# A change to a kernel

A Trainium2 kernel in Tile. Each change is traced through the code before it is run; then its result is given, and at the end why.

## The inputs

The reference program's inputs, by name, type and shape:

~~~text
x: float32 [4, 256, 256]
ctx_512: float32 [4, 64, 64]
g_xattn: float32 [4]
g_ffn: float32 [4]
L0_xattn_Wq: float32 [2048, 256]
L0_xattn_w_kc_q: float32 [16, 128, 192]
L0_xattn_w_kc_kv: float32 [16, 128, 64]
L0_xattn_W_qr: float32 [16, 192, 64]
L0_xattn_W_kr: float32 [16, 64, 64]
L0_xattn_Wo: float32 [256, 2048]
L0_ffn_gate_w: float32 [16, 256]
L0_ffn_gate_b: float32 [16]
L0_ffn_w1: float32 [16, 176, 256]
L0_ffn_b1: float32 [16, 176]
L0_ffn_w2: float32 [16, 256, 176]
L0_ffn_b2: float32 [16, 256]
L0_ffn_w3: float32 [16, 176, 256]
L0_ffn_b3: float32 [16, 176]
L0_ffn_ws1: float32 [352, 256]
L0_ffn_bs1: float32 [352]
L0_ffn_ws2: float32 [256, 352]
L0_ffn_bs2: float32 [256]
L0_ffn_ws3: float32 [352, 256]
L0_ffn_bs3: float32 [352]
L1_xattn_Wq: float32 [2048, 256]
L1_xattn_w_kc_q: float32 [16, 128, 192]
L1_xattn_w_kc_kv: float32 [16, 128, 64]
L1_xattn_W_qr: float32 [16, 192, 64]
L1_xattn_W_kr: float32 [16, 64, 64]
L1_xattn_Wo: float32 [256, 2048]
L1_ffn_w1: float32 [1024, 256]
L1_ffn_b1: float32 [1024]
L1_ffn_w2: float32 [256, 1024]
L1_ffn_b2: float32 [256]
L2_xattn_Wq: float32 [256, 256]
L2_xattn_Wkv_expand: float32 [512, 64]
L2_xattn_Wout: float32 [256, 256]
L2_ffn_weight: float32 [256, 256]
L2_ffn_bias: float32 [256]
L3_xattn_Wq: float32 [256, 256]
L3_xattn_Wkv_expand: float32 [512, 64]
L3_xattn_Wout: float32 [256, 256]
L3_ffn_gate_w: float32 [256, 8]
L3_ffn_w_gate_up: float32 [8, 256, 1024]
L3_ffn_w_down: float32 [8, 512, 256]
L3_ffn_shared_gate_up: float32 [256, 1024]
L3_ffn_shared_down: float32 [512, 256]
~~~

## The kernel

This version passes the check below. Parts that the changes do not touch are left out, as marked.

~~~python
# ... lines 1 to 5 stand in the diff
from concourse import mybir
from concourse.masks import make_identity
from concourse._compat import with_exitstack
F32 = mybir.dt.float32
BF16 = mybir.dt.bfloat16
F16 = mybir.dt.float16
I32 = mybir.dt.int32
U32 = mybir.dt.uint32
AF = mybir.ActivationFunctionType
ALU = mybir.AluOpType
AX = mybir.AxisListType
P = 128
B, S, D = 4, 256, 256
T = B * S
NT = T // P
TH = 512
NG = T // TH
TPG = TH // P
L, DC = 64, 64
NH, DK, CQ, CQH, R = 16, 128, 192, 96, 64
NP = NH // 2
NQ = NH // 4
# ... lines 28 to 31 left out
ROUND = 12582912.0
# ... lines 33 to 38 left out
def _blocks(experts, keep):
    return (T * keep + experts * (P - 1)) // P
# ... lines 41 to 57 left out
def tile_flamingo(ctx: ExitStack, tc: tile.TileContext, a: dict, out: bass.AP):
    nc = tc.nc
    const = ctx.enter_context(tc.tile_pool(name="const", bufs=1))
    sb = ctx.enter_context(tc.tile_pool(name="sb", bufs=2))
    dram = ctx.enter_context(tc.tile_pool(name="dram", bufs=1, space=bass.MemoryType.DRAM))
    psum = ctx.enter_context(tc.tile_pool(name="psum", bufs=2, space=bass.MemoryType.PSUM))
    def ps_mm():
        return psum.tile([P, 512], F32, tag="mm", name="mm", bufs=4)
    def ps_wide():
        return psum.tile([P, 2, 512], F32, tag="wide", name="wide", bufs=2)
    def t4(shape, name, dtype=F32):
        return sb.tile(shape, dtype, tag="t4", name=name, bufs=6)
    def region(tag, cols, name):
        return sb.tile([P, cols], F32, tag=tag, name=name, bufs=1)
    class Carver:
        def __init__(self, *regions):
            self.left = list(regions)
        def __call__(self, shape, dtype=F32):
            n = int(np.prod(shape[1:]))
            words = n if dtype in (F32, I32) else (n + 1) // 2
            i = next(i for i, r in enumerate(self.left) if r.shape[1] >= words)
# ... lines 79 to 87 left out
    def small(shape, name, bufs=3, dtype=F32):
        return sb.tile(shape, dtype, tag=name, name=name, bufs=bufs)
# ... lines 90 to 105 left out
    ident = const.tile([P, P], F32, tag="ident", name="ident")
    make_identity(nc, ident)
    ones = const.tile([P, P], F32, tag="ones", name="ones")
# ... lines 109 to 128 left out
    block = take(NB0)
# ... lines 130 to 137 left out
    before = take(P, left16)
# ... lines 139 to 141 left out
    ident16 = const.tile([P, P], BF16, tag="ident16", name="ident16")
# ... lines 143 to 163 left out
    def head_attention(layer, quant):
        def pieces(w):
            made = whole(a[f"L{layer}_q_out"])(w)
# ... lines 167 to 187 left out
    at = [0, 0]
# ... lines 189 to 191 left out
            w = sb.tile([P, 2048], F32, tag="C", name=f"w_{name}", bufs=C_SLOTS)
# ... lines 193 to 197 left out
    def forward(n):
        for _ in range(min(n, len(waiting))):
            waiting.pop(0)[1]()
    def ready(name):
        while any(name == of for of, _ in waiting):
# ... lines 203 to 210 left out
        for name, parts, at, n in (("w13", P, 0, W0U), ("w2", R2, W0U, 2 * D)):
# ... lines 212 to 215 left out
    def load_experts3(lo, hi, after=None):
# ... lines 217 to 250 left out
    def prepare():
# ... lines 252 to 267 left out
        ps = ps_mm()
# ... lines 269 to 272 left out
        ps = ps_mm()
# ... lines 274 to 297 left out
        yield
    sums0 = [dram.tile([T + P, D], F32, tag=f"sums0{i}", name=f"sums0{i}") for i in range(2)]
    sums3 = [dram.tile([T + P, D], F32, tag="sums3", name="sums3")]
    def zeroed(rows, zeros):
        nc.sync.dma_start(out=rows.rearrange("(p r) d -> p (r d)", p=P), in_=zeros[:, : rows.shape[0] * D // P])
    def tiled(rows, layer):
        order = "(p t) d -> p t d" if layer == 0 else "(t p) d -> p t d"
        return rows[:T].rearrange(order, t=NT)
# ... lines 306 to 308 left out
    def layernorm(g, scalar=False):
        mv = small([P, TPG, 2], "mv")
        for i in range(TPG):
            st = small([P, 6], "st")
            nc.vector.bn_stats(st, x[g * TPG + i])
            nc.vector.bn_aggr(mv[:, i, :], st)
        rstd = small([P, TPG], "rstd")
        nc.scalar.activation(rstd, mv[:, :, 1], AF.Sqrt, bias=eps)
        nc.vector.reciprocal(rstd, rstd)
        xn = []
        if scalar:
            shift = small([P, TPG], "shift")
            nc.vector.scalar_tensor_tensor(shift, mv[:, :, 0], -1.0, rstd, ALU.mult, ALU.mult)
        for i in range(TPG):
            n = sb.tile([P, D], F32, tag="xn", name="xn", bufs=6)
            if scalar:
                nc.scalar.activation(n, x[g * TPG + i], AF.Identity, bias=shift[:, i : i + 1], scale=rstd[:, i : i + 1])
                xn.append(n)
                continue
            kept["normal"] = nc.vector.tensor_scalar(
                n, x[g * TPG + i], mv[:, i, 0:1], rstd[:, i : i + 1], ALU.subtract, ALU.mult
            )
            xn.append(n)
        return xn
    def transposed(tiles, dtype=F32):
        xT = sb.tile([P, 2, TH], dtype, tag="xT", name="xT", bufs=2)
        for c in range(2):
            ps = ps_mm()
            for i, n in enumerate(tiles):
                nc.tensor.transpose(ps[:, i * P : (i + 1) * P], n[:, c * P : (c + 1) * P], ident)
            evacuate(xT[:, c, :], ps)
        return xT
    def normalised():
        out = []
        for g in range(NG):
            xn = layernorm(g)
            out.append((transposed(xn), xn))
        return out
    def mm2(ps, w, xT):
        for c in range(2):
            nc.tensor.matmul(ps, w(c), xT[:, c, :], start=(c == 0), stop=(c == 1))
    def exponentials(e, src):
        groups, n = e.shape[1], e.shape[2]
        mx = sb.tile([P, 16], F32, tag="mx", name="mx", bufs=3)[:, :groups]
        nc.vector.tensor_reduce(mx, src, AX.X, ALU.max)
        nc.vector.tensor_tensor(e, src, mx.unsqueeze(2).to_broadcast([P, groups, n]), ALU.subtract)
        nc.scalar.activation(e, e, AF.Exp)
    def weights(e):
        groups, n = e.shape[1], e.shape[2]
        sm = sb.tile([P, 16], F32, tag="sm", name="sm", bufs=3)[:, :groups]
        nc.vector.tensor_reduce(sm, e, AX.X, ALU.add)
        nc.vector.reciprocal(sm, sm)
        nc.gpsimd.tensor_tensor(e, e, sm.unsqueeze(2).to_broadcast([P, groups, n]), ALU.mult)
# ... lines 362 to 364 left out
    def transposed_pairs(e):
        aT = t4([P, NP, P], "attnT")
        ev = e.rearrange("p h l -> p (h l)")
        for half in range(2):
            ps = ps_mm()
            for i in range(4):
                pr = half * 4 + i
                nc.tensor.transpose(ps[:, i * P : (i + 1) * P], ev[:, pr * P : (pr + 1) * P], ident)
# ... lines 373 to 379 stand in the diff
            next(beside, None)
            if i < NT:
                made[i] = scores(i)
            if i >= 3:
                gated_add(i - 3, outs.pop(i - 3)[:, :D], gate)
            if 1 <= i <= NT:
# ... lines 386 to 391 stand in the diff
            made = first(i)
            if pending is not None:
                second(i - 1, pending)
            pending = made
        second(n - 1, pending)
    def fold_scores0():
        wqk = region("wqk", 2048, "wqk0")
        wide = wqk[:, :1024].rearrange("p (f i s d) -> p f i s d", f=NQ, i=2, s=2)
# ... lines 400 to 402 left out
        for f2 in range(NQ // 2):
            wides = [ps_mm() for _ in range(2)]
            rests = [ps_mm() for _ in range(2)]
# ... lines 406 to 445 left out
    def fold_queries0(f):
        w = loaded[f"L0_qk{f}"]
        w_q = w[:, :1024].rearrange("k (h d) -> k h d", h=4)
        w_kc = w[:, 1024:1792].rearrange("k (h q) -> k h q", h=4)
        for c in range(2):
            for up in range(2):
                ps = ps_mm()
# ... lines 453 to 462 left out
                nc.scalar.copy(
# ... lines 464 to 471 left out
    def fold_output(w_kv, parts):
# ... lines 473 to 475 left out
        for part in parts:
            w_o, n, done = part()
# ... lines 478 to 508 left out
    def latent_attend(qcT, wvo, gate, swapped=False, beside=iter(())):
# ... lines 510 to 551 left out
    def attention0(gate):
        xT = [transposed(layernorm(0))]
# ... lines 554 to 600 left out
        def rest_to_latent(f):
            sums[f, 1] = [ps_mm() for _ in range(2)]
            qrs = [made.pop(6 * f + 2 + g) for g in range(NG)]
            for s in range(2):
                for g in range(NG):
# ... lines 606 to 617 left out
        def finished(f, g):
            for up, ps in enumerate(sums.pop((f, g))):
                last.append(nc.scalar.copy(qcT[g][:, 2 * f + up, :], ps))
        wide = None
        later = prepare()
        last: list = []
        output = fold_output(w_kv0, [lambda: (w_o0, NH, lambda: None)])
        for n in range(6 * NQ + 2):
            f, m = divmod(n, 6)
            if n == 2:
                xT.append(transposed(layernorm(1)))
            if f < NQ:
# ... lines 630 to 632 left out
                if m % 3 == 1 and f >= NQ - 2:
                    next(output)
# ... lines 635 to 642 left out
            if n >= 6:
                next(later, None)
        tanh = nc.scalar.activation(tg, gates, AF.Tanh)
        tc.add_manual_dep(
            tanh.ins,
            last[-1].ins.name,
            mybir.DependencyInfo(mybir.DependencyClass.NoSync, mybir.DependencyReason.SCHED_ONLY),
            reason="its table is that of the exponentials",
# ... lines 651 to 653 left out
        s2 = kept["s2"] = sb.tile([P, 768], F32, tag="hits", name="s2", bufs=1)
# ... lines 655 to 658 left out
        latent_attend(qcT, wvo, gate, swapped=True)
        load_experts0(14, 16)
    def fold1():
        w_qr = ready("L1_qr")[:CQH].rearrange("q (s h r) -> q s h r", s=2, h=NH)
        inner = t4([P, NP, DK], "inner")
        for h8 in range(2):
            w_kcT = ready(f"L1_qk{h8}")[:CQH].rearrange("q (h s k) -> q h s k", h=NP, s=2)
            ps = ps_mm()
# ... lines 667 to 679 stand in the diff
        used("L1_qr")
        w_kr = ready("L1_kv")[:, NH * DC : NH * DC + NP * DC].rearrange("r (i d) -> r i d", i=NP)
        folded = t4([DK, NP, 2, DC], "folded")
        pss = [ps_mm() for _ in range(2)]
        for i in range(NP):
            for j, ps in enumerate(pss):
                rows = slice(j * R, (j + 1) * R)
                nc.tensor.matmul(
                    ps[:, i * DC : (i + 1) * DC], inner[rows, i, :], w_kr[rows, i, :], start=True, stop=True
                )
        for j, ps in enumerate(pss):
            evacuate(folded[:, :, j, :], ps.rearrange("k (i d) -> k i d", i=NP))
        folded = folded.rearrange("k i j d -> k (i j) d")
        yield
        weff = region("weff", 2048, "weff").rearrange("p (c n) -> p c n", c=2)
        for h8 in range(2):
            w_q = ready(f"L1_wq{h8}").rearrange("k (h d) -> k h d", h=NP)
            for c in range(2):
                ps = ps_mm()
# ... lines 699 to 704 left out
                        stop=True,
                    )
                evacuate(weff[:, c, h8 * 512 : (h8 + 1) * 512], ps)
                if c:
                    used(f"L1_wq{h8}")
                yield
        wvo = yield from fold_output(ready("L1_kv")[:, : NH * DC], streamed("L1_wo", 2048, NP))
        used("L1_kv")
# ... lines 713 to 719 stand in the diff
            yield
            xT = transposed(xn)
            for pr in range(NP):
                ps = ps_mm()
                mm2(ps, lambda c: weff[:, c, pr * P : (pr + 1) * P], xT)
                evacuate(qcT[g][:, pr, :], ps)
                if pr % 4 == 3:
                    yield
        for _ in queries(0):
            pass
        latent_attend(qcT, wvo, gate, beside=zip_longest(queries(1), ternary))
        for _ in ternary:
            pass
    def keys_values(layer, kbd, vbd):
        kept[layer] = kbd, vbd = (
# ... lines 735 to 737 left out
        w_kv = loaded[f"L{layer}"][:DC, 1024:1536]
        nc.gpsimd.memset(vbd, 0.0)
        yield
        for half in range(2):
            ps = ps_mm()
            kT = ps[:, : B * L].rearrange("p (b l) -> p b l", b=B)
            nc.tensor.matmul(kT, w_kv[:, half * P : (half + 1) * P], ctxT[:, :, 0, :], start=True, stop=True)
            if layer == 3:
                for i in range(4):
                    nc.scalar.mul(kbd[:, half, :, i, :], kT, which[:, i : i + 1])
                yield
                continue
            for b in range(B):
                nc.vector.tensor_tensor(
                    kbd[:, half, b],
                    kT[:, b : b + 1, :].to_broadcast([P, 4, L]),
                    which.unsqueeze(2).to_broadcast([P, 4, L]),
                    ALU.mult,
                )
        for b in range(B):
            ps = ps_mm()
# ... lines 759 to 762 left out
            for j in range(2):
                rows = slice(j * L, (j + 1) * L)
                if layer == 3:
                    nc.scalar.copy(vbd[rows, b, :, j, :], psv[rows, :, j, :])
                else:
                    evacuate(vbd[rows, b, :, j, :], psv[rows, :, j, :])
            yield
    def attention23(layer, gate, beside):
        kbd, vbd = kept.pop(layer)
        w = loaded[f"L{layer}"]
# ... lines 773 to 775 left out
        def queries(g):
            xn = layernorm(g, layer == 3)
            yield
            xT = transposed(xn)
            yield
            pss = [ps_mm() for _ in range(2)]
            for half, ps in enumerate(pss):
                mm2(ps, lambda c: w_q[:, c, half * P : (half + 1) * P], xT)
            for half, ps in enumerate(pss):
                nc.scalar.mul(xT[:, half, :], ps, 0.25)
            qT.append(xT)
        for _ in queries(0):
            pass
        def scores(t):
            g, i = divmod(t, TPG)
# ... lines 791 to 840 left out
            cT = sb.tile([P, 2 * P], F32, tag="xn", name="ctxTok", bufs=6)
# ... lines 842 to 865 left out
        for _ in beside:
            pass
    def chosen(xT, w, n, keep, bias, gate, cut):
# ... lines 869 to 908 left out
        yield
        return gated, mask
    def placed(mask, n, keep, nb, stride, number, cut, keeping):
        repeated = t4([P, 1024], "repeated")
        places16 = repeated[:, :512].bitcast(F16).rearrange("p (q t) -> p q t", t=NT)
        blocks16 = repeated[:, 512:].bitcast(F16)[:, : nb * NT].rearrange("p (b t) -> p b t", t=NT)
        number16 = cut([P, NT], F16)
        nc.gpsimd.tensor_copy(places16, place.unsqueeze(2).to_broadcast([P, P, NT]))
        nc.gpsimd.tensor_copy(blocks16, block16[:, :nb].unsqueeze(2).to_broadcast([P, nb, NT]))
        nc.gpsimd.tensor_copy(number16, number)
        order = [cut([P, NT, 8 + n]) for _ in range(2)]
# ... lines 920 to 925 left out
        ps = ps_mm()
        pos_ps = ps[:, : (NT + 1) * n].rearrange("p (t e) -> p t e", e=n)
        nc.tensor.matmul(pos_ps, before, m16, start=True, stop=False)
        for j in range(1, NT + 1):
            nc.tensor.matmul(pos_ps[:, j:, :], ones16, m16[:, : NT + 1 - j, :], start=False, stop=(j == NT))
        step, at = 1, 0
        while step < n:
            a_, b_ = order[at], order[1 - at]
            nc.vector.tensor_tensor(b_[:, :, 8:], a_[:, :, 8:], a_[:, :, 8 - step : 8 - step + n], ALU.add)
            step, at = 2 * step, 1 - at
        rank = cut([P, NT, n])
        nc.vector.tensor_tensor(rank, order[at][:, :, 8:], mask, ALU.mult)
        yield
# ... lines 939 to 945 left out
        nc.vector.tensor_tensor(
            per[:, :, :8],
            pos[:, NT, :].unsqueeze(2).to_broadcast([P, n, 8]),
            full.unsqueeze(1).to_broadcast([P, n, 8]),
            ALU.is_gt,
        )
        nc.vector.tensor_reduce(nblocks, per[:, :, :8], AX.X, ALU.add)
        nc.vector.tensor_tensor(
            per, nblocks.unsqueeze(1).to_broadcast([P, n, n]), upto[:, :n, :n], ALU.mult
        )
        nc.vector.tensor_reduce(ends, per, AX.X, ALU.add)
        nc.vector.tensor_tensor(first, ends, nblocks, ALU.subtract)
        place_of = cut([P, NT, n])
        nc.vector.scalar_tensor_tensor(
            place_of, first.unsqueeze(1).to_broadcast([P, NT, n]), float(P), pos[:, :NT, :], ALU.mult, ALU.add
        )
        yield
        dest = cut([P, keep * NT])
        rank2, place2 = (v.rearrange("p t e -> p (t e)") for v in (rank, place_of))
        for k in range(keep):
            nc.vector.scalar_tensor_tensor(own[:, k, :], rank2, float(k + 1), place2, ALU.is_equal, ALU.mult)
        nc.vector.tensor_reduce(dest, own.rearrange("p k (t e) -> p (k t) e", e=n), AX.X, ALU.add)
# ... lines 968 to 971 left out
        nc.vector.tensor_scalar(blk, dest, (1.0 - P) / 2, 1.0 / P, ALU.add, ALU.mult)
        nc.vector.tensor_scalar(blk, blk, ROUND, None, ALU.add)
        nc.vector.tensor_scalar(each, blk, ROUND, None, ALU.subtract)
        nc.vector.scalar_tensor_tensor(
            off16.rearrange("p k t -> p (k t)"), each, -float(P), dest, ALU.mult, ALU.add
        )
        yield
        hit = [cut([P, P, NT], F16) for _ in range(2)]
        val = [cut([P, nb, NT], F16) for _ in range(2)]
        ps = ps_mm()
        src = ps[:, :nb]
        for k in range(keep):
# ... lines 984 to 990 stand in the diff
                    h[:, :, t],
                    v[:, :, t],
                    start=(k == 0 and t == 0),
                    stop=(k == keep - 1 and t == NT - 1),
                )
            yield
        none = cut([P, nb])
        scatter = keeping([P, nb], I32)
# ... lines 999 to 1005 stand in the diff
        used_blocks = keeping([1, 1], I32)
        nc.vector.tensor_copy(used_blocks, ends[0:1, n - 1 : n])
        over = nc.vector.tensor_tensor(
            passed,
            block[:, :nb].unsqueeze(2).to_broadcast([P, nb, n]),
            ends.unsqueeze(1).to_broadcast([P, nb, n]),
            ALU.is_ge,
        )
        behind(over, listed)
        nc.vector.tensor_reduce(expert, passed, AX.X, ALU.add)
        nc.vector.tensor_scalar(expert, expert, n - 1.0, None, ALU.min)
        nc.vector.tensor_scalar(offset, expert[0:1], float(stride), None, ALU.mult)
        return gather, scatter, expert, offset, used_blocks
    def stored(normal, layer, n):
        xd = dram.tile([T, D + n], F32, tag=f"xd{layer}", name=f"xd{layer}")
        for g, xn in enumerate(normal):
            for i, n in enumerate(xn):
                t = g * TPG + i
                nc.sync.dma_start(out=tiled(xd, layer)[:, t, :D], in_=n)
        return xd
    def with_weights(xd, layer, gated):
        nc.sync.dma_start(out=tiled(xd, layer)[:, :, D:], in_=gated)
    class Experts:
        def __init__(self, route, xd, n, nb, stride, width, chunk, sums, w, bias, hTs, between, rows, hot, room):
            self.gather, self.scatter, self.expert, self.offset, self.used = route
            self.xd, self.experts, self.nb, self.stride = xd, n, nb, stride
            self.width, self.chunk, self.n = width, chunk, width // chunk
            self.extra = 0 if bias is None else 1
            self.sums, self.w, self.bias, self.hTs = sums, w, bias, hTs
            self.between = between
            self.rows, self.hot, self.room = rows, hot, room
            self.held: list = []
            self.hits: dict = {}
            self.ring = [sb.tile([P, 4, D], F32, tag="xT", name="ring", bufs=2) for _ in range(2)]
            self.weight: dict = {}
            self.near: dict = {}
            self.xs: dict = {}
            self.at: dict = {}
            self.st: dict = {}
        def fetch(self, b):
            tag, bufs = ("xn", 6) if b < self.sure else ("low", 1)
            xs = sb.tile([P, 272 if b < self.sure else 512], F32, tag=tag, name="xs", bufs=bufs)[:, : D + self.experts]
            nc.gpsimd.indirect_dma_start(
                out=xs,
                out_offset=None,
                in_=self.xd,
                in_offset=bass.IndirectOffsetOnAxis(ap=self.gather[:, b : b + 1].bitcast(U32), axis=0),
            )
            self.xs[b] = xs
        def turn(self, b):
            st = t4([P, 1024], "blk")
            ps = ps_mm()
            for c in range(2):
                nc.tensor.transpose(ps[:, c * P : (c + 1) * P], self.xs[b][:, c * P : (c + 1) * P], ident)
            copied = nc.vector.tensor_copy(st[:, :D], ps[:, :D])
            if b < self.sure:
                for first in [b] * (b == 0) + [b + 4] * (b % 8 == 4):
                    n = min(8, self.sure - first)
                    if n > 0:
                        self.near[first // 8] = small([1, 8], "near", 2, I32)
                        behind(nc.vector.tensor_copy(self.near[first // 8][:, :n], self.offset[0:1, first : first + n]), copied)
            offset = self.near[b // 8][:, b % 8 : b % 8 + 1] if b < self.sure else self.offset[0:1, b : b + 1]
            n = self.experts
            own = small([P, E0], "own")
            at = D + self.width
            w = self.weight[b] = st[:, at : at + 1]
            nc.vector.scalar_tensor_tensor(
                own[:, :n],
                block[:, :n],
                self.expert[:, b : b + 1],
                self.xs.pop(b)[:, D:],
                ALU.is_equal,
                ALU.mult,
# ... lines 1079 to 1081 left out
            self.at[b] = nc.tensor.value_load(
                offset, min_val=0, max_val=self.stride * (self.w.shape[1] // self.stride - 1)
            )
        def up(self, b):
# ... lines 1086 to 1088 left out
            if self.bias is not None:
                nc.tensor.matmul(
                    ps[:, 0, : 2 * n], self.bias[1][:, b : b + 1].to_broadcast([96, P]), self.bias[0], start=True, stop=False
# ... lines 1092 to 1100 left out
                gate, lin = ps[:, 0, :n], ps[:, 0, n : 2 * n]
            else:
# ... lines 1103 to 1111 left out
                gate, lin = ps[:, 0, :n], ps[:, 1, :n]
            nc.scalar.activation(s, gate, AF.Silu)
            self.weighted = nc.vector.scalar_tensor_tensor(s, lin, self.weight.pop(b), s, ALU.mult, ALU.mult)
        def turn_hidden(self, b):
            st, f = self.st[b], self.chunk
            ps = ps_mm()
            k = f + self.extra
            for j in range(self.n):
                nc.tensor.transpose(ps[:k, j * P : (j + 1) * P], st[:, D + j * f : D + j * f + k], ident)
            hT = self.hTs(st, b)
            nc.scalar.copy(hT, ps[:k, : self.n * P])
            self.st[b] = st, hT
        def down(self, b):
            (st, hT), r = self.st.pop(b), self.at.pop(b) + 4 * self.width
            ps = ps_mm()
# ... lines 1127 to 1138 left out
            else:
                nc.scalar.copy(y, ps[:, :D])
            if b in self.hits:
                self.held.append((self.hits.pop(b), y))
                return
            nc.gpsimd.indirect_dma_start(
                out=self.sums[b % len(self.sums)],
                out_offset=bass.IndirectOffsetOnAxis(ap=self.scatter[:, b : b + 1].bitcast(U32), axis=0),
                in_=y,
                in_offset=None,
                compute_op=ALU.add,
            )
        def hit(self, b, room, after=None):
            base, step = self.rows
            row, at = small([P, 1], "row"), small([P, NT], "at")
            copied = nc.vector.tensor_copy(row, self.scatter[:, b : b + 1])
            if after is not None:
                behind(copied, after)
            nc.vector.tensor_scalar(at, base, row, -1.0 / step, ALU.subtract, ALU.mult)
            for h, first in room:
                n = h.shape[1]
                nc.vector.tensor_tensor(
                    h,
                    place.unsqueeze(1).to_broadcast([P, n, P]),
                    at[:, first : first + n].unsqueeze(2).to_broadcast([P, n, P]),
                    ALU.is_equal,
                )
            return room
        def add(self, held):
            for t in range(0, NT, 2):
                ps = ps_mm()
                for u in (t, t + 1):
                    for i, (hits, y) in enumerate(held):
                        h = next(h[:, u - v, :] for h, v in hits if v <= u < v + h.shape[1])
# ... lines 1173 to 1179 stand in the diff
                self.fetch(b)
            if not self.hot:
                self.blocks(0, sure, self.between, 4)
            used = nc.values_load(self.used, min_val=0, max_val=self.nb)
            with tc.If(used > sure):
                self.blocks(sure, self.nb, lambda i: None, 0)
# ... lines 1186 to 1193 stand in the diff
                    self.fetch(i + ahead)
                b = last - self.hot + (i - last // 2) // 5
                if last == self.sure and i >= last // 2 and i % 5 == last // 2 % 5 and b < last:
                    self.hits[b] = self.hit(b, self.room(b), self.weighted)
                if i < last:
                    self.turn(i)
                if i >= first + 2:
                    self.turn_hidden(i - 2)
                if first < i <= last:
# ... lines 1203 to 1205 left out
                between(i)
    def behind(later, sooner):
        tc.add_manual_dep(
            later.ins,
            sooner.ins.name,
            mybir.DependencyInfo(mybir.DependencyClass.NoSync, mybir.DependencyReason.DATA),
            reason="not sooner",
        )
    def in_three(n, first, second, third):
        for i in range(n + 2):
            for k, f in enumerate((first, second, third)):
                if 0 <= i - k < n:
                    f(i - k)
    def ffn0(gate):
        normal = normalised()
        xT = [xt for xt, _ in normal]
        xd = stored([xn for _, xn in normal], 0, E0)
# ... lines 1223 to 1225 left out
        def routing():
            gated, mask = yield from chosen(xT, gate0, E0, K0, gate0_b, gate, cut)
            with_weights(xd, 0, gated)
            route.append((yield from placed(mask, E0, K0, NB0, W0, number0, cut, places)))
        steps = routing()
        next(steps)
        s13 = big[:, S13 : S13 + 4 * HS].rearrange("p (k c n) -> p k c n", k=2, c=2)
        s2 = kept.pop("s2").rearrange("p (f o) -> p f o", f=len(HS0))
        held: dict = {}
        def up(g, f):
            at, n = HS0[f]
            ps = ps_wide()
            for k in range(2):
                mm2(ps[:n, k, :], lambda c: s13[:, k, c, at : at + n], xT[g])
            if f % 2 == 0:
                held[g, f // 2] = t4([P, 2, TH], "shared")
            h = held[g, f // 2][:, f % 2, :]
            nc.scalar.activation(h[:n], ps[:n, 0, :], AF.Silu, bias=shared_b[:n, 0, f : f + 1])
            nc.vector.scalar_tensor_tensor(h[:n], ps[:n, 1, :], shared_b[:n, 1, f : f + 1], h[:n], ALU.add, ALU.mult)
            if f == len(HS0) - 1:
                nc.gpsimd.memset(h[n : n + 1], 1.0)
        def down(t):
            g, i = divmod(t, TPG)
# ... lines 1249 to 1261 stand in the diff
        units = [(up, 0, f) for f in range(3)] + [(up, 1, 0)]
# ... lines 1263 to 1270 stand in the diff
        for _ in steps:
            pass
        placing = route[0]
        expert = placing[2]
        choice = places([96, NB0], BF16)
        nc.vector.tensor_scalar(choice, expert[:96], expert_of, None, ALU.is_equal)
        def hTs(st, b):
            return st[: FC0 + 1, 440:696]
# ... lines 1279 to 1286 stand in the diff
                    ended.append(end.value)
            forward(1)
        added, hits = [], []
        def collect():
            more = []
            for g in range(NG):
                for sums in sums0:
# ... lines 1294 to 1304 stand in the diff
            if i < 2:
                if not hits:
                    hits.append(region("wqk", 2048, "hits"))
                return [(hits[0][:, i * 1024 : (i + 1) * 1024].rearrange("p (t q) -> p t q", t=NT), 0)]
            most = sb.tile([P, 768], F32, tag="hits", name="hits", bufs=1)
            rest = sb.tile([P, 512], F32, tag="low", name="hits", bufs=1)[:, :D]
            return [(h.rearrange("p (t q) -> p t q", q=P), t) for h, t in ((most, 0), (rest, 6))]
        rows = block[:, :NT], float(NT)
        moe = Experts(
            placing, xd, E0, NB0, W0, F0, FC0, sums0, big[:, : E0 * W0], (bias_0, choice), hTs, between, rows, HOT0, room
# ... lines 1315 to 1318 left out
        kept["fold1"] = ended[0]
        load_experts3(0, EARLY3, added[-1])
    def ffn3(gate):
        normal = normalised()
        xT = [xt for xt, _ in normal]
        xd = stored([xn for _, xn in normal], 3, E3)
        cut = Carver(*(region(tag, 2048, "scratch3") for tag in ("weff", "wqk")))
        route: list = []
        def routing():
            gated, mask = yield from chosen(xT, gate3, E3, K3, None, gate, cut)
            with_weights(xd, 3, gated)
            route.append((yield from placed(mask, E3, K3, NB3, W3, number3, cut, cut)))
        steps = routing()
        next(steps)
        gu = loaded["L3_sgu"].rearrange("p (c k n) -> p c k n", c=2, k=2)
        dn = loaded["L3_sd"][:, :1024].rearrange("p (f o) -> p f o", f=4)
        held: dict = {}
        def up(g, f):
            ps = ps_wide()
            for k in range(2):
                mm2(ps[:, k, :], lambda c: gu[:, c, k, f * P : (f + 1) * P], xT[g])
            if f % 2 == 0:
                held[g, f // 2] = t4([P, 2, TH], "shared")
            h = held[g, f // 2][:, f % 2, :]
            nc.scalar.activation(h, ps[:, 0, :], AF.Silu)
            nc.vector.tensor_tensor(h, ps[:, 1, :], h, ALU.mult)
        def down(t):
            g, i = divmod(t, TPG)
            ps = ps_mm()
            for f in range(4):
                nc.tensor.matmul(
                    ps[:, :D],
                    held[g, f // 2][:, f % 2, i * P : (i + 1) * P],
# ... lines 1352 to 1355 left out
            gated_add(t, ps[:, :D], gate)
        units = [(up, 0, f) for f in range(4)] + [(up, 1, 0)]
        for t in range(TPG):
            units += [(down, t)] + ([(up, 1, t + 1)] if t < 3 else [])
        units += [(down, t) for t in range(TPG, NT)]
        for unit, *of in units:
            unit(*of)
            next(steps, None)
        for _ in steps:
# ... lines 1365 to 1373 left out
    def ternary(k):
        return loaded[f"L1_w{k}"][:, :1024].bitcast(BF16)
    def three_terms(terms, v, rest, scalar):
        nc.scalar.copy(terms[0], v)
        nc.vector.tensor_tensor(rest, v, terms[0], ALU.subtract)
        (nc.scalar.copy if scalar else nc.vector.tensor_copy)(terms[1], rest)
        nc.vector.tensor_tensor(terms[2], rest, terms[1], ALU.subtract)
    def ternary1():
        n = D * 1024
        sums = small([P, 2], "sums", 1)
        for k in range(2):
            part = small([P, 16], "part", 2)
            for i in range(4):
                done = nc.vector.tensor_reduce(
                    part[:, i * 4 : (i + 1) * 4],
                    loaded[f"L1_w{k + 1}"][:, i * 512 : (i + 1) * 512].rearrange("p (a b) -> p a b", a=4),
                    AX.X,
                    ALU.add,
                    apply_absolute_value=True,
                )
                behind(done, kept["normal"])
                yield
            nc.vector.tensor_reduce(sums[:, k : k + 1], part, AX.X, ALU.add)
        ps = ps_mm()
        nc.tensor.matmul(ps[:, :2], ones, sums, start=True, stop=True)
        thr = small([P, 2], "thr", 1)
        nthr = small([P, 2], "nthr", 1)
        nc.vector.tensor_scalar(thr, ps[:, :2], 1.0 / n, 0.7, ALU.mult, ALU.mult)
        nc.vector.tensor_scalar(nthr, thr, -1.0, None, ALU.mult)
        for k in range(2):
            for i in range(4):
                v = loaded[f"L1_w{k + 1}"][:, i * 512 : (i + 1) * 512]
                low = sb.tile([P, 512], F32, tag="low", name="low", bufs=1)
                nc.vector.tensor_scalar(low, v, nthr[:, k : k + 1], None, ALU.is_le)
                nc.vector.scalar_tensor_tensor(
                    ternary(k + 1)[:, i * 512 : (i + 1) * 512], v, thr[:, k : k + 1], low, ALU.is_ge, ALU.subtract
                )
                yield
    def ffn1(gate):
        b2_1 = output_bias("b2_1", a["L1_b2"].partition_broadcast(P))
        w1 = ternary(1).rearrange("p (c f) -> p c f", c=2)
        w2 = ternary(2).rearrange("p (f o) -> p f o", f=8)
        hidden = big[:, HIDDEN:].bitcast(BF16).rearrange("p (g k f t) -> p g k f t", g=NG, k=3, f=8)
        def inputs(g):
            two = sb.tile([P, 2, 2, TH], BF16, tag="xT", name="xT", bufs=2)
            more = t4([P, 1024], "more")
            third = more[:, :512].bitcast(BF16).rearrange("p (c t) -> p c t", c=2)
            xn = layernorm(g)
            for c in range(2):
                ps = ps_mm()
                for i, n in enumerate(xn):
                    nc.tensor.transpose(ps[:, i * P : (i + 1) * P], n[:, c * P : (c + 1) * P], ident)
                rest = more[:, 512:]
                nc.scalar.copy(two[:, 0, c, :], ps)
                nc.vector.tensor_tensor(rest, ps, two[:, 0, c, :], ALU.subtract)
                nc.scalar.copy(two[:, 1, c, :], rest)
                nc.vector.tensor_tensor(third[:, c, :], rest, two[:, 1, c, :], ALU.subtract)
            return two[:, 0], two[:, 1], third
        xT = [inputs(0)]
        def up(g):
            for f2 in range(4):
                if g == 0 and f2 == 1:
                    xT.append(inputs(1))
                h = t4([P, 2, TH], "h")
                for j in range(2):
                    f = 2 * f2 + j
                    ps = ps_mm()
                    for k, term in enumerate(xT[g]):
# ... lines 1442 to 1449 left out
                    nc.scalar.activation(h[:, j, :], ps, AF.Gelu, bias=b1_1[:, f : f + 1])
                three_terms([hidden[:, g, k, 2 * f2 : 2 * f2 + 2, :] for k in range(3)], h, h, f2 % 2 == 1)
            return hidden[:, g]
        def down(g, terms):
            for i in range(TPG):
                ps = ps_mm()
# ... lines 1456 to 1460 left out
                            w2[:, f, :],
                            start=(f == 0 and k == 0),
                            stop=(f == 7 and k == 2),
                        )
                y = sb.tile([P, D], F32, tag="xn", name="y", bufs=6)
                nc.vector.tensor_tensor(y, ps[:, :D], b2_1, ALU.add)
                gated_add(g * TPG + i, y, gate)
        in_turn(NG, up, down)
# ... lines 1469 to 1503 stand in the diff
        for i, n in enumerate(xn):
# ... lines 1505 to 1528 stand in the diff
        attention1,
        ffn1,
        lambda gate: keyed(2, gate),
        ffn2,
        lambda gate: keyed(3, gate),
        ffn3,
    ]
    for i, step in enumerate(steps):
        k = 4 * (i % 2) + i // 2
        if step is ffn1:
            kept["weights2"] = weights2(tg[:, 6:7])
        step(tg[:, k : k + 1])
    for i in range(4):
        rows = slice(i * T // 4, (i + 1) * T // 4)
        to, of = (v[rows].rearrange("(p r) d -> p (r d)", r=4) for v in (out, sums3[0]))
        engine = nc.scalar if i % 2 else nc.sync
        engine.dma_start(out=to, in_=of)
def _rope(length, dim):
    f32 = np.float32
    inv = f32(1.0) / np.power(f32(10000.0), np.arange(0, dim, 2, dtype=f32) / f32(dim))
    f = np.arange(length, dtype=f32)[:, None] * inv[None, :].astype(f32)
# ... lines 1550 to 1552 left out
def _layout(i):
    a = {
        "x": i["x"].reshape(T, D),
# ... lines 1556 to 1558 left out
    sin, cos = sin.T.reshape(2, CQH, S), cos.T.reshape(2, CQH, S)
# ... lines 1560 to 1565 left out
    for n in (0, 1):
# ... lines 1567 to 1577 left out
        wo = w["Wo"].T.reshape(NH, DK, D).transpose(1, 0, 2).reshape(DK, -1)
        if n == 0:
            a["L0_rk"], a["L0_kv"], a["L0_wo"] = rk, kv, wo
            wq = w["Wq"].reshape(NQ, 4, DK, D).transpose(0, 2, 1, 3).reshape(NQ, DK, -1)
            kc = w["w_kc_q"].reshape(NQ, 4, DK, CQ).transpose(0, 2, 1, 3).reshape(NQ, DK, -1)
            a["L0_qk"] = np.concatenate([wq, kc], axis=2)
# ... lines 1584 to 1598 left out
    a["L0_s13"] = np.concatenate([_halves(f[k].T) for k in ("ws1", "ws3")], axis=1)
    n = len(HS0) * P
    ws2 = np.pad(np.concatenate([f["ws2"].T, f["bs2"][None]]), ((0, n - HS - 1), (0, 0)))
# ... lines 1602 to 1662 left out
~~~

## The check

Each version is built for the chip and then run in the instruction-level simulator with its race detector on. The run must end, and the outputs must be finite and agree with the reference within bounds. A version can fail by a data race, a semaphore race, a deadlock, NaN or inf, wrong values, a read of memory that it has not written, or a refusal by the build. The simulator fills memory that was never written with NaN and refuses most reads of bytes that still belong to an earlier tile. Tile gives a tile its slot at its first write; tiles of one tag take their slots in the order in which the code first writes them, while other ready work may be reordered; a deadlock over slots is found when the kernel is built.

## Change 1, to the kernel above

~~~diff
--- before.py
+++ after.py
@@ -1,5 +1,5 @@
 from contextlib import ExitStack
-from itertools import zip_longest
+from itertools import chain, zip_longest
 import numpy as np
 import concourse.bass as bass
 import concourse.tile as tile
@@ -373,7 +373,7 @@
             nc.scalar.copy(aT[:, half * 4 : half * 4 + 4, :].rearrange("p i t -> p (i t)"), ps)
         return aT
     def gated_add(t, ps, gate):
-        nc.vector.scalar_tensor_tensor(x[t], ps, gate, x[t], ALU.mult, ALU.add)
+        return nc.vector.scalar_tensor_tensor(x[t], ps, gate, x[t], ALU.mult, ALU.add)
     def in_flight(scores, attend, gate, beside=iter(())):
         made, outs = {}, {}
         for i in range(NT + 3):
@@ -386,6 +386,10 @@
                 weights(made[i - 1])
             if 2 <= i < NT + 2:
                 outs[i - 2] = attend(i - 2, made.pop(i - 2))
+    def paired(steps):
+        for _ in steps:
+            next(steps, None)
+            yield
     def in_turn(n, first, second):
         pending = None
         for i in range(n):
@@ -667,13 +671,14 @@
             for i in range(4):
                 for s in range(2):
                     for j in range(2):
-                        nc.tensor.matmul(
+                        made = nc.tensor.matmul(
                             ps[j * R : (j + 1) * R, i * DK : (i + 1) * DK],
                             w_qr[:, s, h8 * NP + 2 * i + j, :],
                             w_kcT[:, 2 * i + j, s, :],
                             start=(s == 0),
                             stop=(s == 1),
                         )
+                        behind(made, kept["shared"])
             evacuate(inner[:, h8 * 4 : h8 * 4 + 4, :].rearrange("r i k -> r (i k)"), ps)
             used(f"L1_qk{h8}")
             yield
@@ -713,7 +718,7 @@
         return weff, wvo
     def attention1(gate):
         weff, wvo = kept.pop("fold1")
-        ternary = ternary1()
+        ternary = paired(chain(ternary1(), quantised()))
         qcT = latents()
         def queries(g):
             xn = layernorm(g)
@@ -984,7 +989,7 @@
             h, v = hit[k % 2], val[k % 2]
             nc.vector.tensor_tensor(h, places16, off16[:, k : k + 1, :].to_broadcast([P, P, NT]), ALU.is_equal)
             nc.vector.tensor_tensor(v, blocks16, blk16[:, k : k + 1, :].to_broadcast([P, nb, NT]), ALU.is_equal)
-            nc.vector.tensor_tensor(v, v, number16.unsqueeze(1).to_broadcast([P, nb, NT]), ALU.mult)
+            kept["ones"] = nc.vector.tensor_tensor(v, v, number16.unsqueeze(1).to_broadcast([P, nb, NT]), ALU.mult)
             for t in range(NT):
                 nc.tensor.matmul(
                     src,
@@ -999,7 +1004,7 @@
         gather = keeping([P, nb], I32)
         nc.vector.tensor_scalar(none, src, 0.0, spare, ALU.is_equal, ALU.mult)
         nc.vector.scalar_tensor_tensor(scatter, src, -1.0, none, ALU.add, ALU.add)
-        listed = nc.vector.tensor_scalar(gather, scatter, T - 1, None, ALU.bitwise_and)
+        listed = kept["listed"] = nc.vector.tensor_scalar(gather, scatter, T - 1, None, ALU.bitwise_and)
         passed = own.rearrange("p k m -> p (k m)").bitcast(F16)[:, : nb * n].rearrange("p (b e) -> p b e", e=n)
         expert = keeping([P, nb])
         offset = keeping([1, nb], I32)
@@ -1173,7 +1178,8 @@
                         at = (u - t) * D
                         nc.tensor.matmul(ps[:, at : at + D], h, y, start=(i == 0), stop=(i == len(held) - 1))
                 two = stream[:, t : t + 2, :]
-                nc.vector.tensor_tensor(two, ps.rearrange("p (u d) -> p u d", u=2), two, ALU.add)
+                done = nc.vector.tensor_tensor(two, ps.rearrange("p (u d) -> p u d", u=2), two, ALU.add)
+            return done
         def run(self, sure, collect=None):
             self.sure = sure
             for b in range(4):
@@ -1186,8 +1192,7 @@
             if self.hot:
                 self.blocks(0, sure, self.between, 4)
                 last = collect()
-                self.add(self.held)
-                last()
+                last(self.add(self.held))
         def blocks(self, first, last, between, ahead):
             for i in range(first, last + 2):
                 if i + ahead < last:
@@ -1249,13 +1254,16 @@
             ps = ps_mm()
             for f, (_, n) in enumerate(HS0):
                 n += f == len(HS0) - 1
-                nc.tensor.matmul(
+                kept["shared"] = nc.tensor.matmul(
                     ps[:, :D],
                     held[g, f // 2][:n, f % 2, i * P : (i + 1) * P],
                     s2[:n, f, :],
                     start=(f == 0),
                     stop=(f == len(HS0) - 1),
                 )
+            if t >= TPG:
+                behind(gated_add(t, ps[:, :D], gate), kept["listed" if t >= NT - 2 else "ones"])
+                return
             y = sb.tile([P, D], F32, tag="xn", name="y", bufs=6)
             nc.scalar.mul(y, ps[:, :D], gate)
             nc.gpsimd.tensor_tensor(x[t], x[t], y, ALU.add)
@@ -1263,8 +1271,10 @@
         for t in range(TPG):
             units += [(down, t)] + ([(up, 1, t + 1)] if t < 2 else [])
         units += [(down, t) for t in range(TPG, NT)]
-        for unit, *of in units:
+        for i, (unit, *of) in enumerate(units):
             unit(*of)
+            if i > 2:
+                next(steps, None)
             if unit is up and of == [1, 2]:
                 load_experts0(12, 14)
             next(steps, None)
@@ -1279,8 +1289,9 @@
         fold = fold1()
         ended = []
         paced[0] = True
+        next(fold)
         def between(i):
-            if (i == 0 or i > 4 and i % 4 == 1) and not ended:
+            if i % 5 == 4 and not ended:
                 try:
                     next(fold)
                 except StopIteration as end:
@@ -1294,11 +1305,13 @@
                     m = t4([P, TPG, D], "more")
                     nc.sync.dma_start(out=m, in_=tiled(sums, 0)[:, g * TPG : (g + 1) * TPG, :])
                     more.append(m)
-            def last():
+            def last(hot):
+                nc.gpsimd.tensor_tensor(more[2], more[2], more[3], ALU.add)
                 for t in range(0, NT, 2):
                     two, its = stream[:, t : t + 2, :], slice(t % TPG, t % TPG + 2)
-                    for m in more[t // TPG * 2 :][:2]:
+                    for m in more[: 2] if t < TPG else more[2:3]:
                         added.append(nc.vector.tensor_tensor(two, two, m[:, its, :], ALU.add))
+                        behind(added[-1], hot)
             return last
         def room(b):
             i = b - SURE0 + HOT0
@@ -1469,35 +1482,44 @@
         used("L1_w1")
         used("L1_w2")
         load_experts3(EARLY3, E3)
-    def weights2(gate):
+    def quantised():
         w = loaded["L2"][:, 1536:2048].rearrange("p (c d) -> p c d", c=2)
+        q16 = loaded["L2"][:, 1536:2048].bitcast(BF16).rearrange("p (c d q) -> p c d q", c=2, d=2)[:, :, :, :P]
         ws = small([P, 2], "ws", 1)
         inv = small([P, 2], "wsi", 1)
-        largest = nc.vector.tensor_reduce(ws, w, AX.X, ALU.max, apply_absolute_value=True)
-        behind(largest, kept["normal"])
+        behind(nc.vector.tensor_reduce(ws, w, AX.X, ALU.max, apply_absolute_value=True), kept["normal"])
         nc.vector.tensor_scalar(ws, ws, 1e-8, 1.0 / 127.0, ALU.max, ALU.mult)
         nc.vector.reciprocal(inv, ws)
-        wq = t4([P, 2, D], "wq")
         for c in range(2):
-            q = wq[:, c, :]
-            nc.vector.tensor_scalar(q, w[:, c, :], inv[:, c : c + 1], ROUND, ALU.mult, ALU.add)
+            q = w[:, c, :]
+            nc.vector.tensor_scalar(q, q, inv[:, c : c + 1], ROUND, ALU.mult, ALU.add)
             nc.vector.tensor_scalar(q, q, ROUND, 127.0, ALU.subtract, ALU.min)
-            nc.vector.tensor_scalar(q, q, -128.0, ws[:, c : c + 1], ALU.max, ALU.mult)
-        nc.vector.tensor_scalar(wq, wq, gate, None, ALU.mult)
+            nc.vector.tensor_scalar(q16[:, c], q.rearrange("p (d q) -> p d q", d=2), -128.0, None, ALU.max)
+        kept["quantised"] = q16, ws
+        yield
+    def weights2(gate):
+        q16, ws = kept.pop("quantised")
         kept_2 = sb.tile([P, 768], F32, tag="hits", name="kept_2", bufs=1)
-        wqT = kept_2[:, :512].rearrange("p (d o) -> p d o", d=2)
+        wqT = kept_2[:, :256].bitcast(BF16).rearrange("p (d o) -> p d o", d=2)
+        scale, bias = kept_2[:, 256:512], kept_2[:, 512:]
         ps = ps_mm()
+        flat = ps[:, :256].bitcast(BF16)
         for d in range(2):
             for c in range(2):
-                nc.tensor.transpose(
-                    ps[:, d * D + c * P : d * D + (c + 1) * P], wq[:, c, d * P : (d + 1) * P], ident
-                )
-        nc.scalar.copy(wqT.rearrange("p d o -> p (d o)"), ps)
-        bias_2 = kept_2[:1, 512:]
-        nc.sync.dma_start(out=bias_2, in_=a["L2_bias"].partition_broadcast(1))
-        nc.vector.tensor_scalar(bias_2, bias_2, gate[:1], None, ALU.mult)
-        return wqT, bias_2
+                nc.tensor.transpose(flat[:, d * D + c * P : d * D + (c + 1) * P], q16[:, c, d, :], ident16)
+        nc.scalar.copy(wqT.rearrange("p d o -> p (d o)"), flat)
+        nc.sync.dma_start(out=bias, in_=a["L2_bias"].partition_broadcast(P))
+        nc.gpsimd.tensor_scalar(bias, bias, gate, None, ALU.mult)
+        nc.vector.tensor_scalar(ws, ws, gate, None, ALU.mult)
+        spread = sb.tile([P, D], F32, tag="xn", name="spread", bufs=6)
+        for c in range(2):
+            nc.vector.tensor_scalar(spread[:, c * P : (c + 1) * P], ident, ws[:, c : c + 1], None, ALU.mult)
+        ps = ps_mm()
+        nc.tensor.matmul(ps[:, :D], ones, spread, start=True, stop=True)
+        nc.scalar.copy(scale, ps[:, :D])
+        return wqT, scale, bias
     def rounded(g):
+        bias = kept["weights2"][2]
         xn = layernorm(g, True)
         xs = small([P, TPG], "xs")
         xi = small([P, TPG], "xi")
@@ -1505,24 +1527,36 @@
             nc.vector.tensor_reduce(xs[:, i : i + 1], n, AX.X, ALU.max, apply_absolute_value=True)
         nc.vector.tensor_scalar(xs, xs, 1.0 / 127.0, 1e-12, ALU.mult, ALU.max)
         nc.vector.reciprocal(xi, xs)
+        whole_numbers = []
         for i, n in enumerate(xn):
             nc.vector.tensor_scalar(n, n, xi[:, i : i + 1], ROUND, ALU.mult, ALU.add)
-            nc.vector.tensor_scalar(n, n, ROUND, xs[:, i : i + 1], ALU.subtract, ALU.mult)
-        return xn
+            q = n.bitcast(BF16).rearrange("p (d q) -> p d q", d=2)[:, :, :P]
+            nc.vector.tensor_scalar(q, n.rearrange("p (d q) -> p d q", d=2), ROUND, None, ALU.subtract)
+            whole_numbers.append(q)
+        for i in range(TPG):
+            t = g * TPG + i
+            nc.gpsimd.tensor_tensor(x[t], x[t], bias, ALU.add)
+        return whole_numbers, xs
     def ffn2(gate):
         used("L2")
-        wqT, bias_2 = kept.pop("weights2")
-        for g in range(NG):
-            xqT = transposed(kept.pop("rounded") if g == 0 else rounded(g))
+        wqT, scale, _ = kept["weights2"]
+        for g, (xq, xs) in enumerate([kept.pop("rounded"), rounded(1)]):
+            xqT = sb.tile([P, 2, TH], BF16, tag="xT", name="xT", bufs=2)
+            for c in range(2):
+                ps = ps_mm()[:, : TH // 2].bitcast(BF16)
+                for i, q in enumerate(xq):
+                    nc.tensor.transpose(ps[:, i * P : (i + 1) * P], q[:, c, :], ident16)
+                nc.scalar.copy(xqT[:, c, :], ps)
             for i in range(TPG):
                 t = g * TPG + i
                 ps = ps_mm()
-                nc.tensor.matmul(ps[:, :D], ones[:1], bias_2, start=True, stop=False)
                 for d in range(2):
                     nc.tensor.matmul(
-                        ps[:, :D], xqT[:, d, i * P : (i + 1) * P], wqT[:, d, :], start=False, stop=(d == 1)
+                        ps[:, :D], xqT[:, d, i * P : (i + 1) * P], wqT[:, d, :], start=(d == 0), stop=(d == 1)
                     )
-                nc.vector.tensor_tensor(x[t], ps[:, :D], x[t], ALU.add)
+                y = sb.tile([P, D], F32, tag="xn", name="y", bufs=6)
+                nc.vector.scalar_tensor_tensor(y, ps[:, :D], xs[:, i : i + 1], scale, ALU.mult, ALU.mult)
+                nc.gpsimd.tensor_tensor(x[t], x[t], y, ALU.add)
     steps = [
         attention0,
         ffn0,
~~~

### Trace

**1. Hunks in order.**
- Import of `chain`; `gated_add` returns its instruction; new generator `paired`.
- `fold1`: each `inner` matmul gets `behind(made, kept["shared"])`.
- `attention1`: `ternary1` and the new `quantised` advance two steps per turn.
- `placed`: records `kept["ones"]` and `kept["listed"]`.
- `Experts.add` returns `done`, which `run` hands to `last`.
- `ffn0.down`: records `kept["shared"]`; for t ≥ 4 it uses `gated_add` and no `xn` tile.
- `ffn0` units: a second `next(steps)` for i > 2.
- `next(fold)` moves before the `tc.If`; the pace becomes `i % 5 == 4` (tags `t4`, `C`, `mm`).
- `last`: GpSimd sums `more[2] + more[3]`.
- `quantised` and `weights2`: bf16 written in place in `loaded["L2"][:, 1536:2048]`, bf16 transposes, new layout of `kept_2`, new `spread`.
- `rounded` and `ffn2`: bf16 written in place in `xn`, bias added on GpSimd, `rounded(1)` hoisted, new `y` in `xn`.

**2. Do the `kept` names exist when read?** Units 0 to 3 are `up`. Then 4 is down0, 5 up(1,1), 6 down1, 7 up(1,2), 8 down2, 9 down3 and 10 to 13 down4 to down7. Routing steps taken before unit 10: 1 + 3 + 2·7 = 18. Before unit 12: 22. `ones` needs the yields of `chosen`, the three printed yields of `placed`, and one more step. `listed` needs K0 further steps. K0 and most of `chosen` are left out. The old loop offered 15 steps, the new one 22 before the first read of `listed`. `kept["shared"]` is set by down7 before `next(fold)` first runs the body of `fold1`.

**3. Can the new edges form a cycle?** The pairs are matmul after matmul, `gated_add` after `ones` or `listed`, and `added[-1]` after `hot`. Each pair is on one engine, and each edge points at an instruction traced earlier, so program order satisfies all of them. While down4 holds its `mm` slot, `src` of `placed` holds another: 2 of 4. The h8 = 1 matmuls come at i = 4, after the `tc.If`, and point back across it. The direction is still backwards.

**4. `t4` across the If.** `inner` is now written before the branch and holds 1 of 6 slots. In the printed lines a `blk` tile lives from `turn(i)` past `turn_hidden` at i + 2 to `down`, whose call is left out. Four in flight plus `inner` makes five. The fold steps up to `weff` fall at i = 4 (h8 = 1), 9 (`folded`), and 14, 19, 24, 29 (`weff`). Lines 1315 to 1318, which precede `ended[0]`, are left out.

**5. `last`.** `more` is [g0s0, g0s1, g1s0, g1s1]. t = 0 and t = 2 add `more[0]` and `more[1]` at slices 0:2 and 2:4. t = 4 and t = 6 add `more[2]`, which already holds both sums of group 1. Every row gets both sums once. The GpSimd operands are all SBUF.

**6. `paired`.** `ternary1` yields 8 + 8 times and `quantised` once, 17 in all. Turns 1 to 8 take two each. Turn 9 runs `quantised`, and the extra `next` returns None. `for _ in ternary` drains any remainder, so `kept["quantised"]` exists before `weights2`. The code that fills `loaded["L2"]` is left out. The printed tail of `attention1` has no `used` or `forward` call between the new read and the old one. `keys_values` reads columns 1024:1536, outside the overwritten range.

**7. The in-place casts.** 512 words are 1024 bf16 values, viewed as c = 2, d = 2, q = 256 and cut to 128. Output element (c, d, q) lies at byte 1024c + 512d + 2q of the range. Its input lies at byte 1024c + 512d + 4q. Can a write land on a word not yet read?
- The Trainium skill, "VectorE: DVE Perf Modes", warns that a single-source op may run two ports, split on the outermost dimension, and that overlapping operands can then go wrong.
- Here the outermost dimension is d = 2 on both sides. Port 0 reads bytes 0 to 511 and writes 0 to 255. Port 1 reads 512 to 1023 and writes 512 to 767. Neither writes the other's input.
- Within one port, the write for q ends at byte 2q + 1, at or below the word already read. A single ascending stream is safe in the same way.
- The same page says the back end's in-place check counts such overlap as invalid. Whether that refuses hand-written operands, the Trainium skill does not say.

`rounded` has the same geometry in each 256-word `n`. No fp32 read of either range follows.

**8. `weights2`.** `flat` is 512 bf16 values in 256 words. The transposes (d, c) write columns 0, 128, 256 and 384, which cover all that `nc.scalar.copy` reads. The Trainium skill, "PSUM — Partial Sum Buffer", says a transpose writes its input dtype, and 2-byte elements land correctly in aligned even runs. Runs of 128 at byte offsets 0, 256, 512 and 768 qualify. The fill of `ident16` is left out.

`kept_2` splits into 0:256 (`wqT`), 256:512 (`scale`) and 512:768 (`bias`), each written before use. `spread[p, cP + j] = ident[p, j]·ws[p, c]`, so the `ones` matmul with `start=True` gives `scale[·, cP + j] = ws[j, c]·gate`, matching the output column of `wqT`. `ws` has one slot and one tile.

**9. `xn` slots in `ffn2`.** Group 0 holds four of six, and `rounded(1)` asks for four more before the loop. Tiles 5 and 6 fit. Tiles 7 and 8 need group 0 released. Its last readers are the transposes for c = 0 and c = 1. They need two `mm` slots, and `rounded(1)` takes no PSUM tile, so these are next in that tag's order and may run early. All four slots then come free: two go to tiles 7 and 8, two rotate as `y`, each freed by the GpSimd add. `xs` has 2 live tiles of 3, and `xqT` 2 of 2. No cycle forms.

**10. Values in `ffn2`.** The integers −128 to 127 are exact in bf16, and sums of 256 products stay below 2^24. `start=(d == 0)` replaces the removed bias matmul as the opener of the group. `y = ps·xs·scale` has one PSUM input. The bias add follows the `layernorm` reads of `x[t]`, an order Tile tracks, and runs once per tile across `rounded(0)` and `rounded(1)`. The call of `rounded(0)` is left out.

**11. Weighing.** The printed lines show no certain fault. The possible ones, ranked by when they would be met:
1. a missing `kept["listed"]` (step 2) or an unfinished `fold` (step 4), both resting on left-out lines;
2. a refusal of the overlapping casts or of the edge across the If.

The riskiest new access is the cast into `q16[:, c]`. It is closed by `q.rearrange("p (d q) -> p d q", d=2)` with `[:, :, :, :P]`, which keeps each half inside its own input. The version is expected to pass.

Verdict before the run: it passes the check (chance of passing: 62 in 100).

### Result

The version deadlocked.

~~~text
DeadlockException: Deadlock detected!
Tile xs_2064 (needed by I-2067, InstDMACopy from kernel.py::1053) is waiting for a slot of tag 'xn' of pool 'sb' (bufs=6); all of that tag's slots are held by xs_1687, xs_1691, xs_1695, xs_1699, xs_2014, xs_2037.
Tile blk_1722 (needed by I-1717, BassTileConditionalBlock from kernel.py::1190) is waiting for a slot of tag 't4' of pool 'sb' (bufs=6); only 1 of that tag's slots is held (by inner_1665), but this control-flow block can't start until as many are free as its body uses.
Tile w_L1_wq0_2197 (needed by I-2198, InstDMACopy from kernel.py::148) is waiting for a slot of tag 'C' of pool 'sb' (bufs=3); all of that tag's slots are held by w_L1_kv_480, w_L1_qk1_1684, w_L1_qr_304.
If the tiles on a line above must be live at the same time, raise bufs= for their tag or give some of them another tag.
  line 1693, in kernel: with tile.TileContext(nc) as tc:
~~~

## Trying a fix

The message's second line is the root: the conditional block I-1717 needs more free `t4` slots than the 5 that `inner_1665` leaves of `bufs=6`, so its body needs all 6. For `ffn0`, `run` traces the `tc.If` before `self.blocks(0, sure, self.between, 4)`. The added `next(fold)` writes `inner` ahead of that If, while the reads that release it come in the fold step at i = 4 plus the next at i = 9, both behind the If. The `xn` line and the `C` line (waiting for `w_L1_qk1_1684` and others) likely follow from that stall. A repair must first write `inner` after the If, yet keep the number of fold steps. Moving the step to i = 0 does both; more `t4` slots would only cost space.

~~~diff
--- before.py
+++ after.py
@@ -1290,7 +1290,6 @@
         ended = []
         paced[0] = True
-        next(fold)
         def between(i):
-            if i % 5 == 4 and not ended:
+            if (i == 0 or i % 5 == 4) and not ended:
                 try:
                     next(fold)
~~~

No fold tile is then held when the If starts, as in the passing kernel, which also began the fold at i = 0. The step count equals the failing version's, so `ended` fills as before. At i = 9 `inner` and `folded` take 2 `t4` slots beside up to 4 `blk` tiles, which fits 6. The slower pace holds `folded` until later, nearer the four `more` tiles. The rewrites of `weights2` and `ffn2` have not yet been scheduled or simulated and may hide a second fault. Chance of passing: 80 in 100.

The patched version passed the check.

The pass confirms that starting the fold behind the `tc.If` cures the deadlock; the patched version was not run on a chip. It gives up the first fold step ahead of the branch; the slower pace stays. The cause puts reads of `inner` in "the fold step at i = 4": that step writes the second half, and the reads come at i = 9. That more `t4` slots "would only cost space" was not tried. "A repair must first write `inner` after the If" is too strict: the message itself also offers another tag for one of the tiles, which was not tried either.

## Why change 1 failed

The deciding rule comes from the message: a control-flow block cannot start until as many slots of a tag are free as its body uses. It cannot start on fewer and be served the rest slot by slot. The body takes `t4([P, 1024], "blk")` in each `turn`, so the tag is shared with `inner`, and the release of `inner` stands behind the block.

Before the change, `i == 0` in `between` started the fold after the branch, so `inner` held no slot when the block was placed.

On a chip. The build stops while the instructions are being ordered, so no program exists and nothing reaches a chip.

The trace in hindsight. Step 4 reached the place and closed it wrongly: "Four in flight plus `inner` makes five." It counted the branch as a rolling pipeline and assumed, without checking, that a `tc.If` can start before as many slots are free as its body uses. The four is itself unsupported: `range(first, last + 2)` ends at `last + 1`, so the last block's `down` likely comes at i + 2, which makes three `blk` tiles in program order.

The printed code showed `inner` written before the branch and read only after it, and `turn` taking `t4` inside it. The count `nb - sure` is left out, so that the body uses all six slots is known from the message alone. Step 4 should therefore have stayed open on slots, and step 11 ranked it only for an unfinished `fold`.

The counts of steps 2 and 4 (18, 22, 15; i = 4 to 29) recount correctly. The missing `kept["listed"]` did not occur. The in-place casts of step 7 and the edge across the If of step 3 stand in the patched version, and the check accepted both.

To carry over. When a change moves the first write of a pooled tile ahead of a `tc.If` while its readers stay behind it, check whether the branch body uses the same tag. Compare the slots free at entry with the slots that the whole body uses (at most `bufs`), not with its rolling peak.
